# A change to a kernel

A Trainium2 kernel in raw Bass. Each change is traced through the code before it is run; then its result is given, and at the end why.

## The inputs

The reference program's inputs, by name, type and shape:

~~~text
x: float32 [8, 256, 1024]
itok_B_0_2: int32 [8]
itok_B_0_23: int32 [8]
L0_cond_W: float32 [1024, 1024]
L0_cond_lora_A: float32 [5, 1024, 32]
L0_cond_lora_B_w: float32 [1024, 32]
L1_cond_W: float32 [1024, 1024]
L1_cond_b: float32 [1024]
L1_cond_lora_As: float32 [32, 1024, 16]
L1_cond_lora_Bs: float32 [32, 16, 1024]
~~~

## The kernel

This version passes the check below.

~~~python
from contextlib import ExitStack
import concourse.bass as bass
from concourse import mybir
ACT = mybir.ActivationFunctionType
ALU = mybir.AluOpType
BF16 = mybir.dt.bfloat16
F32 = mybir.dt.float32
F32R = mybir.dt.float32r
B, T, D, RA, RB, NL, NS = 8, 256, 1024, 32, 16, 5, 32
S0, S1 = 0.5, 2.0
K = D // 128
H = K // 2
U = RA + RB
NWARM = 7
class Order:
    def __init__(self, names):
        self.names = list(names)
        self.at = {n: i + 1 for i, n in enumerate(self.names)}
        assert len(self.at) == len(self.names)
MO = [4, 5, 6, 7, 0, 1, 2, 3]
M0 = MO[0]
def split_pieces(m):
    return [(0, 256), (256, 512), (512, 1024)] if m == M0 else [(0, 1024)]
def early_loads():
    out = []
    for n, m in enumerate(MO):
        out.append(("C0", m, 0))
        for p in range(len(split_pieces(m))):
            out.append(("A", m, p))
        if n == 2:
            out.append(("B0", 0, 0))
        if n >= 4:
            out.append(("C1", 2 * (n - 4), 0))
            out.append(("C1", 2 * (n - 4) + 1, 0))
    out += [("A1", 0, 0), ("B1", 0, 0)]
    return out
def lora_kernel(nc, xT, w0, w1T, la, lb, las, lbs, bias, i0, i1, out):
    LOADS = early_loads()
    def batch_steps(b):
        if b == 0:
            steps = ["P1", "P2", "P5", "P6", "D", "Ua", "P7", "U", "P3", "P4"]
        else:
            steps = ["P1", "P2", "P6", "P5", "P7", "D", "U", "P3", "P4"]
        return [n for n in steps if n not in ("Ua", "U") or b + 1 < B]
    PO = [4, 0, 5, 1, 6, 2, 7, 3]
    pe_names = (
        [("M1", i) for i in range(K)] + [("GT", c) for c in range(3)] + [("BP", c) for c in range(2)]
        + [("TR", j) for j in range(2)] + [("TB", g, c) for g in range(2) for c in range(2)]
        + [("M2s", m) for m in range(K - 1)] + [("M2", i) for i in PO] + [("U", 0)]
    )
    for b in range(B):
        pe_names += [(n, b + 1) if n == "U" else (n, b) for n in batch_steps(b) if n != "Ua"]
    pe_at = Order(pe_names).at
    def identity(kind, m, p):
        if kind == "A":
            lo, hi = split_pieces(m)[p]
            return [("I", kind, m)] if lo <= 128 * m < hi else []
        return [("I", kind, m)] if (kind, m < 4) in (("C0", True), ("C1", False)) else []
    act_prog, dve_prog = [("TAB",)], [("WM",)] + identity(*LOADS[0])
    for n, (kind, m, p) in enumerate(LOADS):
        if n + 1 < len(LOADS):
            dve_prog += identity(*LOADS[n + 1])
        if (kind, m, p) == ("C0", M0, 0):
            dve_prog.append(("HD", "A", M0, 0))
        if (kind, m, p) != ("A", M0, 0):
            act_prog.append(("H", kind, m, p))
        if kind == "B0":
            act_prog.append(("ZB",))
        dve_prog.append(("L", kind, m, p))
        if kind == "B0":
            dve_prog.append(("LB",))
    for i in range(K):
        act_prog += [("MR", i), ("MH", i)]
        dve_prog.append(("ML", i))
    dve_prog += [("TM",)]
    act_prog += [("TMH",), ("GTS", 0), ("GTS", 1)]
    dve_prog += [("TML",), ("GTS", 2)]
    for c in range(2):
        act_prog.append(("BT", c))
        dve_prog.append(("BR", c))
        act_prog += [("BQ", c, q) for q in (1, 2, 3)]
    for j in range(2):
        act_prog.append(("GR", j))
    for g in range(2):
        for c in range(2):
            dve_prog.append(("RG", g, c))
    def prepare(b):
        act_prog.extend([("aH", b), ("gH", b), ("xH", b, 0), ("xH", b, 1)])
        dve_prog.extend([("aL", b), ("gL", b), ("xL", b, 0), ("xL", b, 1)])
    prepare(0)
    act_prog += [("SH", 0, n) for n in range(1, 5)] + [("RH", 0)]
    dve_prog += [("SL", 0, n) for n in range(1, 5)] + [("RL", 0)]
    act_prog += [("NR", 0), ("NR", 1), ("TH", 1, 0), ("TH", 1, 1), ("NR", 2), ("NR", 3), ("UH", 0)]
    act_prog += [("TH", 1, 2), ("TH", 1, 3)] + [("TH", 2, k) for k in range(H)] + [("E1", 0)]
    dve_prog += [("T1", 0), ("T2", 0), ("T1", 1), ("T2", 1), ("TL", 1, 0), ("TL", 1, 1)]
    dve_prog += [("T1", 2), ("T2", 2), ("T1", 3), ("T2", 3), ("U2", 0), ("UT", 0), ("UL", 0)]
    dve_prog += [("TL", 1, 2), ("TL", 1, 3)] + [("TL", 2, k) for k in range(H)]
    prepare(1)
    act_prog += [("E2", 0)] + [("TH", 3, k) for k in range(H)] + [("NH", k) for k in range(H)]
    dve_prog += [("T3", k) for k in range(H)] + [("TL", 3, k) for k in range(H)]
    act_prog += [("E3", 0), ("UH", 1)] + [("TH", 4, k) for k in range(H)]
    dve_prog += [("C22a", 0)] + [("NL", k) for k in range(H)] + [("TL", 4, k) for k in range(H)]
    act_prog += [("SH", 1, n) for n in range(1, 5)] + [("E4", 0), ("RH", 1)]
    dve_prog += [("C11", 0), ("C22b", 0), ("U2", 1), ("UT", 1), ("UL", 1), ("C12", 0)]
    dve_prog += [("SL", 1, n) for n in range(1, 5)] + [("RL", 1)]
    for b in range(1, B):
        more = b + 1 < B
        act_prog.append(("E1", b))
        dve_prog.append(("C11", b))
        if more:
            prepare(b + 1)
            act_prog.insert(len(act_prog) - 1, ("E2", b))
        else:
            act_prog.append(("E2", b))
        act_prog.append(("E3", b))
        dve_prog += [("C22a", b), ("C22b", b)]
        if more:
            act_prog += [("UH", b + 1)] + [("SH", b + 1, n) for n in range(1, 5)]
            dve_prog += [("U2", b + 1), ("UT", b + 1), ("UL", b + 1)] + [("SL", b + 1, n) for n in range(1, 4)]
        act_prog.append(("E4", b))
        dve_prog.append(("C12", b))
        if more:
            act_prog.append(("RH", b + 1))
            dve_prog += [("SL", b + 1, 4), ("RL", b + 1)]
    act_at, dve_at = Order(act_prog).at, Order(dve_prog).at
    P2BANK = [3, 4, 1, 2, 5, 6, 7, 0]
    XBANK, ZBANK, YBANK, DBANK, UBANK = (6, 1), 7, 0, 3, 5
    ctx = ExitStack()
    with ctx:
        sem = lambda n: ctx.enter_context(nc.semaphore(n))
        base = -(-nc.sbuf_base // 64) * 64
        arena = ctx.enter_context(nc.sbuf_tensor("arena", [128, (nc.sbuf_usable_end - base) // 4 - 16], F32))
        used = [0]
        def at(name, shape, dt, offset):
            return nc.alloc_sbuf_tensor_at(name, [128] + shape, dt, offset=base + offset)
        def region(size):
            o = used[0]
            used[0] += size
            return o
        ABLK, CBLK = 2144 * 4, 4096
        oA = region(K * ABLK)
        oC1 = region(K * CBLK)
        oMA = region(2 * K * 512 * 4)
        oM1 = region(K * 512 * 4)
        oQ = region(62016)
        assert base + used[0] <= nc.sbuf_usable_end - 64
        A = at("A", [K, 2144], F32R, oA)
        C1 = at("C1", [K, 2, 512], F32R, oC1)
        C0 = at("C0", [K, 2, 512], F32R, oQ)
        A1 = at("A1", [2, K, B * RB], F32R, oQ + 32768)
        B1 = at("B1", [2, D], F32R, oQ + 40960)
        rawB1 = at("rawB1", [D], F32, oQ + 49152)
        gts = at("gts", [D], F32, oQ + 49152)
        ZB = at("ZB", [K, 64], F32R, oQ + 53248)
        Tm = at("Tm", [B, RA], F32, oQ + 55296)
        THL = at("THL", [2, B, RA], F32R, oQ + 56320)
        ident = at("ident", [128], F32, oQ + 59392)
        mask = at("mask", [B], F32, oQ + 59904)
        rawA = [at(f"rawA{i}", [D], F32, oMA + 4096 * i) for i in range(4)]
        rawC = [at(f"rawC{i}", [512], F32, oMA + 16384 + 2048 * i) for i in range(4)]
        rawB0 = at("rawB0", [K, RA], F32, oMA + 24576)
        rawA1 = at("rawA1", [B, K, RB], F32, oMA + 25600)
        warm = at("warm", [512], BF16, oM1)
        scrap = at("scrap", [16], F32, oM1 + 1024)
        Brep = at("Brep", [D], F32, oQ + 8192)
        Bt = at("Bt", [D], F32, oQ + 12288)
        MA = at("MA", [2, K, 512], F32R, oMA)
        M1 = at("M1", [K, 512], F32, oM1)
        TT = at("TT", [4, 2, H, 512], F32R, oA)
        N22 = at("N22", [H, 512], F32, oA + 49152)
        M22 = at("M22", [2, H, 512], F32R, oC1 + 16384)
        T2r = at("T2r", [H, 512], F32, oC1 + 16384)
        tmp = at("tmp", [T], F32, oA + 65536)
        Rg = at("Rg", [2, D], F32, oQ)
        R = at("R", [D], F32R, oQ + 8192)
        zo = [at("zo11", [512], F32, oQ + 12288), at("zo12", [512], F32, oQ + 14336),
              at("zo22", [512], F32, oA + 66560), at("zo21", [512], F32, oM1 + 8192)]
        Rraw = at("Rraw", [D], F32, oQ + 16384)
        xraw = at("xraw", [K, T], F32, oQ + 20480)
        STA = [at(f"STA{i}", [T], F32R, oQ + 28672 + 2048 * i) for i in range(2)]
        STB = [at(f"STB{i}", [T], F32R, oQ + 29696 + 2048 * i) for i in range(2)]
        G = at("G", [K, B * RB], F32, oQ + 32768)
        slot = at("slot", [K, 192], F32R, oQ + 36864)
        X1 = at("X1", [2, H, T], F32R, oQ + 43008)
        X2 = [at("X20", [2, H, T], F32R, oQ + 51200), at("X21", [2, H, T], F32R, oM1)]
        rawA0 = at("rawA0", [K, RA], F32, oQ + 59968)
        ones = at("ones", [T], F32, oQ + 60992)
        SH = at("SH", [4, 2, H, 128], F32R, oC1)
        bank = [ctx.enter_context(nc.psum_tensor(f"bank{i}", [128, 512], F32)) for i in range(8)]
        s_pe, s_act, s_dve = sem("s_pe"), sem("s_act"), sem("s_dve")
        s_pool = sem("s_pool")
        d_A = [sem(f"d_A{i}") for i in range(4)]
        d_A0p = [sem(f"d_A0p{i}") for i in range(3)]
        d_C = [sem(f"d_C{i}") for i in range(4)]
        d_B0, d_A1, d_B1, d_bias, d_one = sem("d_lb"), sem("d_las"), sem("d_lbs"), sem("d_bias"), sem("d_one")
        d_x, d_a0, d_R = sem("d_x"), sem("d_a0"), sem("d_R")
        d_z = [sem(f"d_z{i}") for i in range(4)]
        pool_prog = ["id0", "ident", "mk0", "mk1", "mask", "zb", "Rraw", "ones", "slot"]
        pool_prog += [("SA", 0, n) for n in (1, 3, 2, 4)] + [("T4", k) for k in range(H)]
        pool_prog += [("SA", b, n) for b in range(1, B) for n in (1, 3, 2, 4)]
        pool_at = Order(pool_prog).at
        c_index = {}
        for kind, m, _ in LOADS:
            if kind in ("C0", "C1"):
                c_index[kind, m] = len(c_index)
        c_order = sorted(c_index, key=c_index.get)
        def last_a(m):
            return len(split_pieces(m)) - 1
        block = ctx.enter_context(nc.Block())
        @block.gpsimd
        def _(eng):
            eng.memset(ident[:, :], 0.0).then_inc(s_pool, 1)
            eng.wait_ge(s_pool, pool_at["id0"])
            eng.affine_select(out=ident[:, :], in_=ident[:, :], compare_op=ALU.not_equal, fill=1.0, base=0,
                              pattern=[[-1, 128]], channel_multiplier=1).then_inc(s_pool, 1)
            eng.memset(mask[:, :], S0).then_inc(s_pool, 1)
            eng.wait_ge(s_pool, pool_at["mk0"])
            eng.affine_select(out=mask[:, :], in_=mask[:, :], compare_op=ALU.is_ge, fill=0.0, base=0,
                              pattern=[[-RB, B]], channel_multiplier=1).then_inc(s_pool, 1)
            eng.wait_ge(s_pool, pool_at["mk1"])
            eng.affine_select(out=mask[:, :], in_=mask[:, :], compare_op=ALU.is_ge, fill=0.0, base=RB - 1,
                              pattern=[[RB, B]], channel_multiplier=-1).then_inc(s_pool, 1)
            eng.memset(ZB[:, :, 0:RA].bitcast(F32), 0.0).then_inc(s_pool, 1)
            eng.wait_ge(s_pe, pe_at["BP", 0])
            eng.memset(Rraw[:, :], 0.0).then_inc(s_pool, 1)
            for i in range(2):
                eng.memset(STA[i][:, :].bitcast(F32), 0.0)
                eng.memset(STB[i][:, :].bitcast(F32), 0.0)
            eng.memset(ones[:, :], 1.0).then_inc(s_pool, 1)
            eng.wait_ge(s_pe, pe_at["TB", 1, 1])
            eng.memset(slot[:, :, :].bitcast(F32), 0.0).then_inc(s_pool, 1)
            for op in pool_prog[9:]:
                if op[0] == "T4":
                    k = op[1]
                    eng.wait_ge(s_act, act_at["MR", H + k])
                    eng.wait_ge(s_dve, dve_at["T2", k])
                    ins = eng.tensor_tensor(M1[:, H + k, :], M1[:, H + k, :], T2r[:, k, :], ALU.subtract)
                else:
                    _, b, n = op
                    xa1, xa2, xb1, xb2 = (xraw[:, k:k + H, c:c + 128] for c in (0, 128) for k in (0, H))
                    if n == 1:
                        eng.wait_ge(s_dve, dve_at["xL", b, 1])
                        ins = eng.tensor_tensor(xb2, xb1, xb2, ALU.add)
                    elif n == 3:
                        eng.wait_ge(s_pool, pool_at["SA", b, 1])
                        ins = eng.tensor_tensor(xb1, xa1, xb1, ALU.subtract)
                    elif n == 2:
                        eng.wait_ge(s_pool, pool_at["SA", b, 3])
                        ins = eng.tensor_tensor(xa1, xb2, xa1, ALU.subtract)
                    else:
                        eng.wait_ge(s_pool, pool_at["SA", b, 2])
                        ins = eng.tensor_tensor(xa2, xa2, xa1, ALU.subtract)
                ins.then_inc(s_pool, 1)
        def parts(kind, m, p):
            if kind == "A":
                lo, hi = split_pieces(m)[p]
                n = MO.index(m)
                s, v = (d_A0p[p], 16) if m == M0 else (d_A[n % 4], 16 * (n // 4 + (n % 4 != 0)))
                return rawA[n % 4][:, lo:hi], A[:, m, lo:hi], A[:, m, 1088 + lo:1088 + hi], s, v
            if kind in ("C0", "C1"):
                n = c_index[kind, m]
                c = C0 if kind == "C0" else C1
                return rawC[n % 4][:, :], c[:, m, 0, :], c[:, m, 1, :], d_C[n % 4], 16 * (n // 4 + 1)
            if kind == "B0":
                return rawB0[:, :, :], A[:, :, D:D + RA], A[:, :, D + RA:D + 2 * RA], d_B0, 16
            if kind == "A1":
                h, l = (A1[:, x, :, :].rearrange("p k (b r) -> p b k r", b=B) for x in range(2))
                return rawA1[:, :, :, :], h, l, d_A1, 16 * B
            return rawB1[:, :], B1[:, 0, :], B1[:, 1, :], d_B1, 16 * B
        def xhl(b, half, p, k, c):
            return (X1 if half == 0 else X2[b % 2])[:, p, k, c]
        def s_raw(n):
            k, c = {1: (H, 128), 2: (0, 0), 3: (0, 128), 4: (H, 0)}[n]
            return xraw[:, k:k + H, c:c + 128]
        def t_raw(n, k):
            return {1: M1[:, k, :], 2: T2r[:, k, :], 3: bank[P2BANK[k]][:, :], 4: M1[:, H + k, :]}[n]
        @block.sync
        def _(eng):
            def load(kind, m, p):
                if kind == "A":
                    lo, hi = split_pieces(m)[p]
                    n = MO.index(m)
                    if n >= 4:
                        eng.wait_ge(s_dve, dve_at["L", "A", MO[n - 4], last_a(MO[n - 4])])
                    s = d_A0p[p] if m == M0 else d_A[n % 4]
                    eng.dma_start(rawA[n % 4][:, lo:hi], w0[128 * m:128 * (m + 1), lo:hi]).then_inc(s, 16)
                elif kind in ("C0", "C1"):
                    n = c_index[kind, m]
                    if n >= 4:
                        k0, m0 = c_order[n - 4]
                        eng.wait_ge(s_dve, dve_at["L", k0, m0, 0])
                    o = 512 * (kind == "C1")
                    eng.dma_start(rawC[n % 4][:, :], w1T[128 * m:128 * (m + 1), o:o + 512]).then_inc(d_C[n % 4], 16)
                elif kind == "B0":
                    eng.dma_start(rawB0[:, :, :], lb).then_inc(d_B0, 16)
                elif kind == "A1":
                    for b in range(B):
                        eng.dma_start(rawA1[:, b, :, :], las[bass.ds(ia1[b], 1), :, :, :].rearrange(
                            "o p k r -> p (o k) r")).then_inc(d_A1, 16)
                elif kind == "B1":
                    for b in range(B):
                        eng.dma_start(rawB1[RB * b:RB * (b + 1), :], lbs[bass.ds(ia1[b], 1), :, :].rearrange(
                            "o r n -> (o r) n")).then_inc(d_B1, 16)
            ia0, ia1 = [], []
            for n, (kind, m, p) in enumerate(LOADS):
                if kind == "A1":
                    for b in range(B):
                        ia1.append(eng.value_load(i1[0:1, b:b + 1], min_val=0, max_val=NS - 1))
                load(kind, m, p)
            for b in range(B):
                ia0.append(eng.value_load(i0[0:1, b:b + 1], min_val=0, max_val=NL - 1))
            def load_a0(b):
                if b >= 1:
                    eng.wait_ge(s_dve, dve_at["aL", b - 1])
                eng.dma_start(rawA0[:, :, :], la[bass.ds(ia0[b], 1), :, :, :].rearrange(
                    "o p k r -> p (o k) r")).then_inc(d_a0, 16)
            def load_x(b):
                if b >= 1:
                    eng.wait_ge(s_dve, dve_at["SL", b - 1, 4])
                eng.dma_start(xraw[:, :, :], xT[b]).then_inc(d_x, 16)
            def load_r(b):
                g, q = divmod(b, 4)
                if b >= 1:
                    eng.wait_ge(s_dve, dve_at["RL", b - 1])
                for o in (0, 64):
                    eng.dma_start(Rraw[o:o + 32, :], Rg[32 * q:32 * q + 32, g, :]).then_inc(d_R, 16)
                    eng.dma_start(Rraw[o + 32:o + 48, :], lbs[bass.ds(ia1[b], 1), :, :].rearrange(
                        "o r n -> (o r) n")).then_inc(d_R, 16)
            def store(b, i, j, z):
                c = slice(512 * j, 512 * (j + 1))
                eng.dma_start(out[T * b + 128 * i:T * b + 128 * (i + 1), c], zo[z][:, :]).then_inc(d_z[z], 16)
            load_a0(0)
            eng.wait_ge(s_pe, pe_at["BP", 0])
            load_x(0)
            eng.wait_ge(s_pool, pool_at["Rraw"])
            for o in (48, 112):
                eng.dma_start(Rraw[o:o + 1, :], bias).then_inc(d_bias, 16)
            eng.wait_ge(s_pool, pool_at["ones"])
            for i in range(2):
                for o in (48, 112):
                    eng.dma_start(STA[i][o:o + 1, :].bitcast(F32), ones[0:1, :]).then_inc(d_one, 16)
            eng.wait_ge(s_dve, dve_at["RG", 1, 1])
            load_r(0)
            load_x(1)
            load_a0(1)
            for b in range(B):
                if b + 1 < B:
                    load_r(b + 1)
                eng.wait_ge(s_dve, dve_at["C11", b])
                store(b, 0, 0, 0)
                if b + 2 < B:
                    load_a0(b + 2)
                eng.wait_ge(s_dve, dve_at["C22b", b])
                store(b, 1, 1, 2)
                eng.wait_ge(s_dve, dve_at["C12", b])
                store(b, 0, 1, 1)
                if b + 2 < B:
                    load_x(b + 2)
                eng.wait_ge(s_act, act_at["E4", b])
                store(b, 1, 0, 3)
            for i in range(4):
                eng.wait_ge(d_z[i], 16 * B)
        @block.scalar
        def _(eng):
            def copy(o, i, scale=1.0):
                return eng.activation(o, i, ACT.Copy, scale=scale)
            for op in act_prog:
                k = op[0]
                if k == "TAB":
                    eng.wait_ge(s_dve, dve_at["WM",])
                    ins = copy(scrap[:, 8:16], scrap[:, 0:8])
                elif k == "H":
                    _, kind, m, p = op
                    raw, h, _, s, v = parts(kind, m, p)
                    eng.wait_ge(s, v)
                    if ("I", kind, m) in dve_at:
                        lo, hi = split_pieces(m)[p] if kind == "A" else (0, 512)
                        if kind != "A" or lo <= 128 * m < hi:
                            eng.wait_ge(s_dve, dve_at["I", kind, m])
                    ins = copy(h, raw, S1 if kind == "B1" else 1.0)
                elif k == "ZB":
                    eng.wait_ge(s_pool, pool_at["zb"])
                    ins = copy(ZB[:, :, RA:2 * RA], rawB0[:, :, :])
                elif k == "MH":
                    i = op[1]
                    eng.wait_ge(s_pe, pe_at["M1", i])
                    if i == 0:
                        eng.wait_ge(s_dve, dve_at["L", *LOADS[-1]])
                    ins = copy(MA[:, 0, i, :], bank[i][:, :])
                elif k == "MR":
                    eng.wait_ge(s_pe, pe_at["M1", op[1]])
                    ins = copy(M1[:, op[1], :], bank[op[1]][:, :])
                elif k == "TMH":
                    eng.wait_ge(s_dve, dve_at["TM",])
                    ins = copy(THL[:, 0, :, :], Tm[:, :, :])
                elif k == "GTS":
                    c = op[1]
                    eng.wait_ge(s_pe, pe_at["GT", c])
                    ins = copy(gts[:, 352 * c:352 * (c + 1)], bank[c][:, 0:352])
                elif k == "BT":
                    c = op[1]
                    eng.wait_ge(s_pe, pe_at["BP", c])
                    ins = copy(Bt[0:32, 512 * c:512 * (c + 1)], bank[3 + c][32:64, :], S0)
                elif k == "BQ":
                    _, c, q = op
                    n = slice(512 * c, 512 * (c + 1))
                    eng.wait_ge(s_dve, dve_at["BR", c])
                    ins = copy(Brep[32 * q:32 * q + 32, n], Brep[0:32, n])
                elif k == "GR":
                    j = op[1]
                    eng.wait_ge(s_pe, pe_at["TR", j])
                    ins = copy(G[:, 4 * j:4 * j + 4, :].rearrange("p k n -> p (k n)"), bank[1 + j][:, :], S1)
                elif k == "RH":
                    b = op[1]
                    eng.wait_ge(d_bias, 32)
                    eng.wait_ge(d_R, 64 * (b + 1))
                    if b >= 1:
                        eng.wait_ge(s_pe, pe_at["P4", b - 1])
                    ins = copy(R[:, :], Rraw[:, :])
                elif k == "xH":
                    _, b, h = op
                    eng.wait_ge(d_x, 16 * (b + 1))
                    if b == 0:
                        eng.wait_ge(s_pe, pe_at["TB", 1, 1])
                    elif h == 0:
                        eng.wait_ge(s_pe, pe_at["P1", b - 1])
                    elif b == 1:
                        eng.wait_ge(s_dve, dve_at["TL", 1, H - 1])
                    else:
                        eng.wait_ge(s_pe, pe_at["P4", b - 2])
                    ins = copy(xhl(b, h, 0, slice(0, H), slice(0, T)), xraw[:, H * h:H * (h + 1), :])
                elif k == "aH":
                    b = op[1]
                    eng.wait_ge(d_a0, 16 * (b + 1))
                    if b == 0:
                        eng.wait_ge(s_pool, pool_at["slot"])
                    else:
                        eng.wait_ge(s_pe, pe_at["U", b - 1])
                    ins = copy(slot[:, :, 64:64 + RA], rawA0[:, :, :])
                elif k == "gH":
                    b = op[1]
                    if b == 0:
                        eng.wait_ge(s_act, act_at["GR", 1])
                    ins = copy(slot[:, :, 64 + RA:64 + U], G[:, :, RB * b:RB * (b + 1)])
                elif k == "SH":
                    _, b, n = op
                    eng.wait_ge(s_pool, pool_at["SA", b, n])
                    if b == 0:
                        eng.wait_ge(s_pe, pe_at["M2s", 3])
                    else:
                        eng.wait_ge(s_pe, pe_at[{1: "P5", 2: "P6", 3: "P7", 4: "P3"}[n], b - 1])
                    ins = copy(SH[:, n - 1, 0, :, :], s_raw(n))
                elif k == "NR":
                    i = op[1]
                    eng.wait_ge(s_pe, pe_at["M2", H + i])
                    ins = copy(N22[:, i, :], bank[P2BANK[H + i]][:, :])
                elif k == "NH":
                    i = op[1]
                    eng.wait_ge(s_pool, pool_at["T4", i])
                    eng.wait_ge(s_dve, dve_at["TL", 2, i])
                    ins = copy(M22[:, 0, i, :], N22[:, i, :])
                elif k == "TH":
                    _, n, i = op
                    if n == 4:
                        eng.wait_ge(s_pool, pool_at["T4", i])
                        eng.wait_ge(s_dve, dve_at["NL", i])
                    else:
                        eng.wait_ge(s_dve, dve_at[f"T{n}", i])
                    ins = copy(TT[:, n - 1, 0, i, :], t_raw(n, i))
                elif k == "UH":
                    b = op[1]
                    eng.wait_ge(s_pe, pe_at["U", b])
                    if b >= 2:
                        eng.wait_ge(s_pe, pe_at["P4", b - 2])
                    else:
                        eng.wait_ge(d_one, 64)
                    ins = copy(STA[b % 2][0:U, :], bank[UBANK][0:U, 0:T])
                elif k in ("E1", "E2", "E3", "E4"):
                    b = op[1]
                    z = int(k[1]) - 1
                    eng.wait_ge(s_pe, pe_at[("P1", "P6", "P7", "P4")[z], b])
                    if b >= 1:
                        eng.wait_ge(d_z[z], 16 * b)
                    ins = copy(zo[z][:, :], bank[XBANK[b % 2]][:, :])
                ins.then_inc(s_act, 1)
        @block.vector
        def _(eng):
            def rest(o, i, h):
                return eng.tensor_tensor(o, i, h.bitcast(F32), ALU.subtract)
            eye = ident[:, :]
            for op in dve_prog:
                k = op[0]
                if k == "HD":
                    raw, h, _, s, v = parts(*op[1:])
                    eng.wait_ge(s, v)
                    ins = eng.tensor_copy(h, raw)
                elif k == "WM":
                    eng.memset(scrap[:, :], 0.0)
                    ins = eng.memset(warm[:, :], 0.0)
                elif k == "I":
                    _, kind, m = op
                    p = 0
                    if kind == "A":
                        p = [n for n, (lo, hi) in enumerate(split_pieces(m)) if lo <= 128 * m < hi][0]
                    raw, _, _, s, v = parts(kind, m, p)
                    o = (128 * m - (split_pieces(m)[p][0] if kind == "A" else 0)) % (D if kind == "A" else 512)
                    eng.wait_ge(s, v)
                    eng.wait_ge(s_pool, pool_at["ident"])
                    ins = eng.tensor_tensor(raw[:, o:o + 128], raw[:, o:o + 128], eye, ALU.add)
                elif k == "L":
                    _, kind, m, p = op
                    raw, h, l, s, v = parts(kind, m, p)
                    if ("H", kind, m, p) in act_at:
                        eng.wait_ge(s_act, act_at["H", kind, m, p])
                    else:
                        eng.wait_ge(s_dve, dve_at["HD", kind, m, p])
                    if kind == "B1":
                        ins = eng.scalar_tensor_tensor(out=l, in0=raw, scalar=S1, in1=h.bitcast(F32),
                                                       op0=ALU.mult, op1=ALU.subtract)
                    else:
                        ins = rest(l, raw, h)
                elif k == "LB":
                    ins = rest(A[:, :, 1088 + D:1088 + D + RA], rawB0[:, :, :], A[:, :, D:D + RA])
                elif k == "ML":
                    i = op[1]
                    eng.wait_ge(s_act, act_at["MH", i])
                    ins = rest(MA[:, 1, i, :], bank[i][:, :], MA[:, 0, i, :])
                elif k == "TM":
                    eng.wait_ge(s_pe, pe_at["GT", 2])
                    eng.wait_ge(s_pool, pool_at["mask"])
                    ins = eng.tensor_tensor(Tm[:, :, :], bank[2][:, 320:352].unsqueeze(1).to_broadcast([128, B, RA]),
                                            mask[:, :].unsqueeze(2).to_broadcast([128, B, RA]), ALU.mult)
                elif k == "TML":
                    eng.wait_ge(s_act, act_at["TMH",])
                    ins = rest(THL[:, 1, :, :], Tm[:, :, :], THL[:, 0, :, :])
                elif k == "GTS":
                    ins = eng.tensor_copy(gts[:, 704:D], bank[2][:, 0:320])
                elif k == "BR":
                    c = op[1]
                    eng.wait_ge(s_act, act_at["BT", c])
                    ins = eng.scalar_tensor_tensor(out=Brep[0:32, 512 * c:512 * (c + 1)], in0=bank[3 + c][0:32, :],
                                                   scalar=S0, in1=Bt[0:32, 512 * c:512 * (c + 1)],
                                                   op0=ALU.mult, op1=ALU.add)
                elif k == "RG":
                    _, g, c = op
                    eng.wait_ge(s_pe, pe_at["TB", g, c])
                    eng.wait_ge(s_act, act_at["BQ", c, 3])
                    ins = eng.tensor_tensor(Rg[:, g, 512 * c:512 * (c + 1)], bank[(5 + 2 * g + c) % 8][:, :],
                                            Brep[:, 512 * c:512 * (c + 1)], ALU.add)
                elif k == "RL":
                    eng.wait_ge(s_act, act_at["RH", op[1]])
                    ins = rest(R[64:128, :], Rraw[64:128, :], R[64:128, :])
                elif k == "xL":
                    _, b, h = op
                    eng.wait_ge(s_act, act_at["xH", b, h])
                    a = slice(0, H), slice(0, T)
                    ins = rest(xhl(b, h, 1, *a), xraw[:, H * h:H * (h + 1), :], xhl(b, h, 0, *a))
                elif k == "SL":
                    _, b, n = op
                    eng.wait_ge(s_act, act_at["SH", b, n])
                    ins = rest(SH[:, n - 1, 1, :, :], s_raw(n), SH[:, n - 1, 0, :, :])
                elif k == "aL":
                    eng.wait_ge(s_act, act_at["aH", op[1]])
                    ins = rest(slot[:, :, 128:128 + RA], rawA0[:, :, :], slot[:, :, 64:64 + RA])
                elif k == "gL":
                    b = op[1]
                    eng.wait_ge(s_act, act_at["gH", b])
                    ins = rest(slot[:, :, 128 + RA:128 + U], G[:, :, RB * b:RB * (b + 1)], slot[:, :, 64 + RA:64 + U])
                elif k == "T1":
                    i = op[1]
                    eng.wait_ge(s_pe, pe_at["M2", i])
                    eng.wait_ge(s_act, act_at["MR", i])
                    ins = eng.tensor_tensor(M1[:, i, :], bank[P2BANK[i]][:, :], M1[:, i, :], ALU.subtract)
                elif k == "T2":
                    i = op[1]
                    eng.wait_ge(s_act, act_at["NR", i])
                    eng.wait_ge(s_dve, dve_at["T1", i])
                    ins = eng.tensor_tensor(T2r[:, i, :], N22[:, i, :], M1[:, i, :], ALU.subtract)
                elif k == "T3":
                    i = op[1]
                    bk = bank[P2BANK[i]]
                    ins = eng.tensor_tensor(bk[:, :], N22[:, i, :], bk[:, :], ALU.subtract)
                elif k == "TL":
                    _, n, i = op
                    eng.wait_ge(s_act, act_at["TH", n, i])
                    ins = rest(TT[:, n - 1, 1, i, :], t_raw(n, i), TT[:, n - 1, 0, i, :])
                elif k == "NL":
                    i = op[1]
                    eng.wait_ge(s_act, act_at["NH", i])
                    ins = rest(M22[:, 1, i, :], N22[:, i, :], M22[:, 0, i, :])
                elif k == "U2":
                    b = op[1]
                    eng.wait_ge(s_act, act_at["UH", b])
                    ins = eng.tensor_copy(STA[b % 2][64:64 + U, :], bank[UBANK][0:U, 0:T])
                elif k == "UT":
                    ins = rest(tmp[0:U, :], bank[UBANK][0:U, 0:T], STA[op[1] % 2][0:U, :])
                elif k == "UL":
                    b = op[1]
                    eng.wait_ge(s_dve, dve_at["UT", b])
                    ins = eng.tensor_tensor(STB[b % 2][0:U, :], bank[UBANK][64:64 + U, 0:T], tmp[0:U, :], ALU.add)
                elif k in ("C11", "C22a", "C22b", "C12"):
                    b = op[1]
                    z, bk, n = {"C11": (0, ZBANK, "P2"), "C22a": (2, YBANK, "P5"), "C22b": (2, DBANK, "D"),
                                "C12": (1, YBANK, "P3")}[k]
                    eng.wait_ge(s_pe, pe_at[n, b])
                    if k == "C22b":
                        eng.wait_ge(s_dve, dve_at["C22a", b])
                    else:
                        eng.wait_ge(s_act, act_at[("E1", "E2", "E3")[z], b])
                    ins = eng.tensor_tensor(zo[z][:, :], bank[bk][:, :], zo[z][:, :], ALU.add)
                ins.then_inc(s_dve, 1)
        @block.tensor
        def _(eng):
            mm = eng.matmul
            signals = []
            def done(ins, *name):
                signals.append(name)
                ins.then_inc(s_pe, 1)
            eng.wait_ge(s_dve, dve_at["WM",])
            for _ in range(NWARM):
                mm(bank[7][:, :], warm[:, 0:128], warm[:, :], start=True, stop=True)
            AH = lambda m, lo, hi: A[:, m, lo:hi]
            AL = lambda m, lo, hi: A[:, m, 1088 + lo:1088 + hi]
            for m in MO:
                start, stop = m == M0, m == MO[-1]
                eng.wait_ge(s_act, act_at["H", "C0", m, 0])
                for i in range(K):
                    c = slice(128 * i, 128 * (i + 1))
                    p = [n for n, (lo, hi) in enumerate(split_pieces(m)) if lo <= 128 * i < hi][0]
                    first = 128 * i == split_pieces(m)[p][0]
                    if first:
                        if (m, p) == (M0, 0):
                            eng.wait_ge(s_dve, dve_at["HD", "A", m, p])
                        else:
                            eng.wait_ge(s_act, act_at["H", "A", m, p])
                    mm(bank[i][:, :], AH(m, c.start, c.stop), C0[:, m, 0, :], start=start, stop=False)
                    if i == 0:
                        eng.wait_ge(s_dve, dve_at["L", "C0", m, 0])
                    mm(bank[i][:, :], AH(m, c.start, c.stop), C0[:, m, 1, :], start=False, stop=False)
                    if first:
                        eng.wait_ge(s_dve, dve_at["L", "A", m, p])
                    ins = mm(bank[i][:, :], AL(m, c.start, c.stop), C0[:, m, 0, :], start=False, stop=stop)
                    if stop:
                        done(ins, "M1", i)
            eng.wait_ge(s_act, act_at["H", "A1", 0, 0])
            eng.wait_ge(s_dve, dve_at["L", "A1", 0, 0])
            eng.wait_ge(s_dve, dve_at["LB",])
            for c in range(3):
                o = 352 * c
                eng.wait_ge(s_dve, dve_at["ML", c])
                for n, (x, a) in enumerate(((0, AL), (1, AH), (0, AH))):
                    for m in range(K):
                        ins = mm(bank[c][:, 0:352], A1[:, x, m, :], a(m, o, o + 352),
                                 start=(n == 0 and m == 0), stop=(n == 2 and m == K - 1))
                done(ins, "GT", c)
            eng.wait_ge(s_act, act_at["ZB",])
            for c in range(2):
                C = (C0, C1)[c]
                eng.wait_ge(s_dve, dve_at["ML", 3 + c])
                if c == 1:
                    eng.wait_ge(s_dve, dve_at["L", "C1", K - 1, 0])
                for m in range(K):
                    mm(bank[3 + c][0:64, :], A[:, m, D:D + 64], C[:, m, 0, :], start=(m == 0), stop=False)
                    ins = mm(bank[3 + c][0:64, :], ZB[:, m, :], C[:, m, 1, :], start=False, stop=(m == K - 1))
                done(ins, "BP", c)
            eng.wait_ge(s_act, act_at["GTS", 1])
            eng.wait_ge(s_dve, dve_at["GTS", 2])
            for j in range(2):
                for n in range(4):
                    i = 4 * j + n
                    ins = eng.transpose(bank[1 + j][:, 128 * n:128 * (n + 1)], gts[:, 128 * i:128 * (i + 1)], ident[:, :])
                done(ins, "TR", j)
            eng.wait_ge(s_dve, dve_at["TML",])
            eng.wait_ge(s_dve, dve_at["L", "B1", 0, 0])
            eng.wait_ge(s_dve, dve_at["ML", K - 1])
            for g in range(2):
                for c in range(2):
                    bk = bank[(5 + 2 * g + c) % 8]
                    for n, (x, y) in enumerate(((0, 1), (1, 0), (0, 0))):
                        ins = mm(bk[:, :], THL[:, x, 4 * g:4 * g + 4, :].rearrange("p b r -> p (b r)"),
                                 B1[:, y, 512 * c:512 * (c + 1)], start=(n == 0), stop=(n == 2))
                    done(ins, "TB", g, c)
            for m in range(K):
                for i in range(K) if m < K - 1 else PO:
                    bk = bank[P2BANK[i]]
                    if m == 0:
                        if i < 2:
                            eng.wait_ge(s_dve, dve_at["BR", i])
                        elif i < 4:
                            eng.wait_ge(s_act, act_at["GR", i - 2])
                        else:
                            eng.wait_ge(s_dve, dve_at["RG", *divmod(i - 4, 2)])
                    c = (128 * i, 128 * (i + 1))
                    mm(bk[:, :], AH(m, *c), C1[:, m, 0, :], start=(m == 0), stop=False)
                    mm(bk[:, :], AH(m, *c), C1[:, m, 1, :], start=False, stop=False)
                    ins = mm(bk[:, :], AL(m, *c), C1[:, m, 0, :], start=False, stop=(m == K - 1))
                    if m == K - 1:
                        done(ins, "M2", i)
                if m < K - 1:
                    done(ins, "M2s", m)
            TA, TB_ = slice(0, 128), slice(128, 256)
            def low_rank(b, passes=(0, 1)):
                if 0 in passes:
                    eng.wait_ge(s_dve, dve_at["xL", b, 1])
                    eng.wait_ge(s_dve, dve_at["gL", b])
                    if b == 0:
                        eng.wait_ge(s_act, act_at["NR", 0])
                    else:
                        eng.wait_ge(s_dve, dve_at["UL", b - 1])
                for p in passes:
                    for k in range(K):
                        w = slot[:, k, 64:192] if p == 0 else slot[:, k, 0:128]
                        ins = mm(bank[UBANK][:, 0:T], w, xhl(b, k // H, p, k % H, slice(0, T)),
                                 start=(p == 0 and k == 0), stop=(p == 1 and k == K - 1))
                if 1 in passes:
                    done(ins, "U", b)
            def product(bk, x, m, start, lead=None, stop=True):
                for n, (px, pm) in enumerate(((1, 0), (0, 1), (0, 0))):
                    for k in range(H):
                        if lead is not None:
                            lead(n, k)
                        ins = mm(bk[:, :], x(px, k), m(pm, k), start=(start and n == 0 and k == 0),
                                 stop=(stop and n == 2 and k == H - 1), skip_group_check=True)
                return ins
            def delta(bk, b, tok, j, start=False):
                c = slice(512 * j, 512 * (j + 1))
                mm(bk[:, :], STB[b % 2][:, tok], R[:, c], start=start, stop=False, skip_group_check=True)
                return mm(bk[:, :], STA[b % 2][:, tok], R[:, c], start=False, stop=True, skip_group_check=True)
            low_rank(0)
            for b in range(B):
                bX, bZ, bY, bD = bank[XBANK[b % 2]], bank[ZBANK], bank[YBANK], bank[DBANK]
                xa1, xb1 = (lambda p, k, t=t: xhl(b, 0, p, k, t) for t in (TA, TB_))
                xa2, xb2 = (lambda p, k, t=t: xhl(b, 1, p, k, t) for t in (TA, TB_))
                s = {n: (lambda p, k, n=n: SH[:, n - 1, p, k, :]) for n in range(1, 5)}
                tt = {n: (lambda p, k, n=n: TT[:, n - 1, p, k, :]) for n in range(1, 5)}
                def made(n):
                    if b > 0:
                        return None
                    def lead(p, k):
                        if p == 0:
                            eng.wait_ge(s_act, act_at["TH", n, k] if n < 5 else act_at["NH", k])
                        elif p == 1:
                            eng.wait_ge(s_dve, dve_at["TL", n, k] if n < 5 else dve_at["NL", k])
                    return lead
                for step in batch_steps(b):
                    if step == "P1":
                        if b >= 2:
                            eng.wait_ge(s_act, act_at["E4", b - 2])
                        elif b == 0:
                            eng.wait_ge(s_act, act_at["NR", P2BANK.index(XBANK[0]) - H])
                        else:
                            eng.wait_ge(s_dve, dve_at["TL", 3, P2BANK.index(XBANK[1])])
                        ins = product(bX, xa1, lambda p, k: MA[:, p, k, :], True)
                    elif step == "P2":
                        if b >= 1:
                            eng.wait_ge(s_dve, dve_at["C11", b - 1])
                        else:
                            eng.wait_ge(s_act, act_at["NR", P2BANK.index(ZBANK) - H])
                        product(bZ, xa2, lambda p, k: MA[:, p, H + k, :], True, stop=False)
                        eng.wait_ge(s_dve, dve_at["UL", b])
                        eng.wait_ge(s_dve, dve_at["RL", b])
                        ins = delta(bZ, b, TA, 0)
                    elif step == "P6":
                        eng.wait_ge(s_act, act_at["E1", b])
                        eng.wait_ge(s_dve, dve_at["SL", b, 2])
                        ins = product(bX, s[2], tt[2], False, made(2))
                    elif step == "P5":
                        if b >= 1:
                            eng.wait_ge(s_dve, dve_at["C12", b - 1])
                        else:
                            eng.wait_ge(s_act, act_at["NR", P2BANK.index(YBANK) - H])
                        eng.wait_ge(s_dve, dve_at["SL", b, 1])
                        ins = product(bY, s[1], tt[1], True, made(1))
                    elif step == "P7":
                        eng.wait_ge(s_act, act_at["E2", b])
                        eng.wait_ge(s_dve, dve_at["SL", b, 3])
                        ins = product(bX, s[3], tt[3], False, made(3))
                    elif step == "D":
                        if b >= 1:
                            eng.wait_ge(s_dve, dve_at["C22b", b - 1])
                        else:
                            eng.wait_ge(s_dve, dve_at["TL", 3, P2BANK.index(DBANK)])
                        ins = delta(bD, b, TB_, 1, start=True)
                    elif step == "Ua":
                        low_rank(b + 1, (0,))
                        continue
                    elif step == "U":
                        low_rank(b + 1, (1,) if b == 0 else (0, 1))
                        continue
                    elif step == "P3":
                        eng.wait_ge(s_dve, dve_at["C22a", b])
                        eng.wait_ge(s_dve, dve_at["SL", b, 4])
                        product(bY, s[4], lambda p, k: M22[:, p, k, :], False, made(5), stop=False)
                        ins = delta(bY, b, TA, 1)
                    elif step == "P4":
                        eng.wait_ge(s_act, act_at["E3", b])
                        product(bX, xb2, tt[4], False, made(4), stop=False)
                        ins = delta(bX, b, TB_, 0)
                    done(ins, step, b)
            assert signals == [tuple(n) for n in pe_names]
_INS = ["xT", "w0", "w1T", "la", "lb", "las", "lbs", "bias", "i0", "i1"]
def kernel(**inputs):
    import numpy as np
    import concourse.bacc as bacc
    from concourse.bass_utils import run_bass_kernel_spmd
    g = {n: np.asarray(v) for n, v in inputs.items()}
    c = np.ascontiguousarray
    arrays = {
        "xT": c(g["x"].reshape(B, T, K, 128).transpose(0, 3, 2, 1)),
        "w0": c(g["L0_cond_W"]),
        "w1T": c(g["L1_cond_W"].T),
        "la": c(g["L0_cond_lora_A"].reshape(NL, K, 128, RA).transpose(0, 2, 1, 3)),
        "lb": c(g["L0_cond_lora_B_w"].reshape(K, 128, RA).transpose(1, 0, 2)),
        "las": c(g["L1_cond_lora_As"].reshape(NS, K, 128, RB).transpose(0, 2, 1, 3)),
        "lbs": c(g["L1_cond_lora_Bs"]),
        "bias": c(g["L1_cond_b"].reshape(1, D)),
        "i0": c(g["itok_B_0_2"].reshape(1, B)),
        "i1": c(g["itok_B_0_23"].reshape(1, B)),
    }
    nc = bacc.Bacc("TRN2", target_bir_lowering=False, num_devices=1)
    args = [nc.dram_tensor(n, arrays[n].shape, mybir.dt.from_np(arrays[n].dtype), kind="ExternalInput").ap()
            for n in _INS]
    out = nc.dram_tensor("out", (B * T, D), F32, kind="ExternalOutput").ap()
    lora_kernel(nc, *args, out)
    r = run_bass_kernel_spmd(nc, [arrays], core_ids=[0])
    return r.results[0]["out"].reshape(B, T, D)
~~~

## The check

Each version is built for the chip and then run in the instruction-level simulator with its race detector on. The run must end, and the outputs must be finite and agree with the reference within bounds. A version can fail by a data race, a semaphore race, a deadlock, NaN or inf, wrong values, a read of memory that it has not written, or a refusal by the build. The simulator fills memory that was never written with NaN and refuses most reads of bytes that still belong to an earlier tile. The race detector takes semaphore waits and drains, with what follows from them, as order. Queue order serves between TensorE's matmuls and transposes, except in the row-tile case below; on another engine it does not order a compute instruction's write after an earlier compute instruction's read, whatever the distance. It also counts as data races, when nothing orders them, two engines on one PSUM bank and 32-partition quadrant, reads included; two matmuls from different row tiles of one tiling mode into one bank and quadrant; and two Pool instructions in which different Q7 cores both read or both write the same 16 partitions, the cores being counted from each operand's start partition. A wait on an engine's compute instruction covers its earlier compute instructions. Most reads of SBUF or PSUM bytes last written under another tensor's name are refused, padding included.

## Change 1, to the kernel above

~~~diff
--- before.py
+++ after.py
@@ -39,8 +39,10 @@
     def batch_steps(b):
         if b == 0:
             steps = ["P1", "P2", "P5", "P6", "D", "Ua", "P7", "U", "P3", "P4"]
+        elif b + 1 < B:
+            steps = ["P1", "P2", "P6", "P5", "P7", "D", "U", "P3", "P4"]
         else:
-            steps = ["P1", "P2", "P6", "P5", "P7", "D", "U", "P3", "P4"]
+            steps = ["P1", "P5", "P6", "D", "P7", "P2", "P3", "P4"]
         return [n for n in steps if n not in ("Ua", "U") or b + 1 < B]
     PO = [4, 0, 5, 1, 6, 2, 7, 3]
     pe_names = (
@@ -106,14 +108,16 @@
     for b in range(1, B):
         more = b + 1 < B
         act_prog.append(("E1", b))
-        dve_prog.append(("C11", b))
         if more:
+            dve_prog.append(("C11", b))
             prepare(b + 1)
             act_prog.insert(len(act_prog) - 1, ("E2", b))
         else:
             act_prog.append(("E2", b))
         act_prog.append(("E3", b))
         dve_prog += [("C22a", b), ("C22b", b)]
+        if not more:
+            dve_prog.append(("C11", b))
         if more:
             act_prog += [("UH", b + 1)] + [("SH", b + 1, n) for n in range(1, 5)]
             dve_prog += [("U2", b + 1), ("UT", b + 1), ("UL", b + 1)] + [("SL", b + 1, n) for n in range(1, 4)]
@@ -780,6 +784,9 @@
                             eng.wait_ge(s_dve, dve_at["C22b", b - 1])
                         else:
                             eng.wait_ge(s_dve, dve_at["TL", 3, P2BANK.index(DBANK)])
+                        if b == B - 1:
+                            eng.wait_ge(s_dve, dve_at["UL", b])
+                            eng.wait_ge(s_dve, dve_at["RL", b])
                         ins = delta(bD, b, TB_, 1, start=True)
                     elif step == "Ua":
                         low_rank(b + 1, (0,))
~~~

### Trace

1. The diff, hunk by hunk.
- Hunk 1: TensorE order for b=7 goes from P1,P2,P6,P5,P7,D,P3,P4 to P1,P5,P6,D,P7,P2,P3,P4. It touches banks X=1, Z=7, Y=0, D=3 and the `s_pe` counts through `pe_names`.
- Hunk 2: `("C11", 7)` moves behind C22a and C22b in `dve_prog`. It touches zo[0], bank 7 and the `s_dve` counts.
- Hunk 3: step D at b=7 gains `s_dve` waits on UL 7 and RL 7. It touches STA[1], STB[1] and R.

2. Counts. `pe_names` and the tensor loop both use `batch_steps(b)`, so the assert on `signals` holds. For b=1..6, `more` is true and C11 is still appended before `prepare`, so those trips are unchanged. For b=7 each name appears once. No buffer, shape or operand is new.

3. Queues at b=7.
- PE: P1,P5,P6,D,P7,P2,P3,P4.
- ACT: E1,E2,E3,E4.
- DVE: C22a,C22b,C11,C12.
- SP: wait C11, store zo[0]; wait C22b, store zo[2]; wait C12, store zo[1]; wait E4, store zo[3].

4. Is there a cycle?
- P1 waits for E4 5. E1 waits for P1 and `d_z[0]>=112`. P5 waits for C12 6 and SL 7,1. P6 waits for E1 and SL 7,2.
- D waits for C22b 6, UL 7 and RL 7, all queued in trip 6. RL 7 needs RH 7, which needs P4 6 and `d_R>=512`. `load_r(7)` is issued at the top of SP trip 6.
- E2 waits for P6 and `d_z[1]>=112`. P7 waits for E2. P2 waits for C11 6. E3 waits for P7 and `d_z[2]>=112`.
- C22a waits for P5 and E3, C22b for D, C11 for P2 and E1. P3 waits for C22a, which needs only P7 and earlier steps.
- P4 waits for E3, C12 for P3 and E2, E4 for P4.
- The `d_z` values of 112 come from stores of batch 6, which wait only on batch 6 work. Every edge points backwards, so the run ends.

5. The accumulations. Bank 1 still sees P1 (start), E1, P6, E2, P7, E3, P4, E4, each pair joined by the waits above. Bank 0 sees P5 (start), C22a, P3, C12. Bank 7 holds P2 alone and bank 3 holds D alone. Each start falls in its own bank, and the Trainium skill, "PSUM — Partial Sum Buffer", says a first matmul clears bits only in the bank it writes. The sums are those of the old order.

6. Bank reuse.
- P5 7 writes bank 0 after `dve_at["C12", b - 1]`.
- D 7 writes bank 3 after C22b 6, and P2 7 writes bank 7 after C11 6.
- C11 7 reads bank 7 after `pe_at["P2", 7]`, with no later writer.

7. Which waits of P2 used to cover P5, P6 and D, which now run before it?
- P1 reads X1 and MA. `low_rank(7)` in trip 6 waited for xL 7,1, and P1 has not moved.
- P5 reads SH[0] behind `dve_at["SL", b, 1]`; SL waited for SH on ACT, so both halves are written. P6 and P7 are covered by SL 7,2 and SL 7,3. TT was complete in batch 0.
- D reads STB[1], STA[1] and R. UL 7 covers U2 7, which waited for UH 7. RL 7 waited for RH 7. The added lines supply exactly the order that P2 gave before.
- P2 keeps its own waits, and reads X2[1], written by xH/xL 7,1. No batch 9 overwrites it.

8. DVE neighbours. The queue runs C12 6, SL 7,4, RL 7, C22a 7, C22b 7, C11 7, C12 7. Does a read-modify-write of zo lack order?
- C22a updates zo[2] after E3 7, which waited for store 6 by `d_z[2]`. C22b waits on `dve_at["C22a", b]`.
- C11 updates zo[0] after `act_at["E1", 7]`, which waited for `d_z[0]`. C12 updates zo[1] after E2 7.
- The three buffers sit at oQ+12288, oQ+14336 and oA+66560, 2048 bytes each, and are disjoint.

9. Who waits on C11 7? Only SP, since there is no P2 8. Its first store now starts later. The wait on C22b is then already met, because C22b precedes C11 on DVE and a wait covers earlier instructions. Each `d_z[i]` has one store in flight and reaches 128.

10. Do waits of batch-8 preparation use the PE names of batch 7? `prepare(8)`, SH 8 and RH 8 are not emitted. SH 7 waits on P5, P6, P7 and P3 of batch 6, whose order is unchanged.

11. No fault was found. The riskiest moved access is D's read of R, STA[1] and STB[1] ahead of P2, closed by `eng.wait_ge(s_dve, dve_at["UL", b])` and `dve_at["RL", b]`. The version should pass.

Verdict before the run: it passes the check (chance of passing: 95 in 100).

### Result

The version passed the check. It also gave the right result on a Trainium2 chip.

## Why change 1 passed

A near version failed with a data race:

~~~text
RaceCondition: Single-core race (core 0)
READ(R_83) without proper synchronization with prior op WRITE(R_83) which is DVE instruction #222, but this READ is only synchronized with DVE instructions through #220.
Prior Instruction I-1680 : DVE TensorTensor wait:S[s_act]>=191 out=[dt.float32r@R_83_set+65536:[[1024, 64], [1, 1024]]] in=[dt.float32@Rraw_88_set+65536:[[1024, 64], [1, 1024]], dt.float32@R_83_set+65536:[[1024, 64], [1, 1024]]] op=AluOpType.subtract  update:S[s_dve]++1
[cut]
~~~

From that version to this one:

~~~diff
--- before.py
+++ after.py
@@ -785,4 +785,7 @@
                         else:
                             eng.wait_ge(s_dve, dve_at["TL", 3, P2BANK.index(DBANK)])
+                        if b == B - 1:
+                            eng.wait_ge(s_dve, dve_at["UL", b])
+                            eng.wait_ge(s_dve, dve_at["RL", b])
                         ins = delta(bD, b, TB_, 1, start=True)
                     elif step == "Ua":
~~~

The new order for b=7 puts D ahead of P2. P2 held TensorE's waits on UL and RL, and they also covered D. D's `delta` reads `R[:, c]`, whose partitions 64 to 127 are rewritten by RL, so D needs its own wait: `eng.wait_ge(s_dve, dve_at["RL", b])` under `if b == B - 1:`.

The near version lacks that block. Its message names the writer: a DVE subtract into R_83 over 64 partitions, waiting on `s_act>=191`. `("RH", 1)` is position 107 in `act_prog` and each trip adds 14, so 107 + 6×14 = 191 is RH 7 and the writer is RL 7.

`("RL", 1)` is position 125 in `dve_prog` and each trip adds 16, giving 221. The unsignalled `scrap` memset makes it #222. Two back, #220 is C12 6, which P5 7 waits for. The reader is cut from the message, but in the code D is the only step of batch 7 that reads R before P2's wait on RL 7.

UL 7 precedes C12 6 on VectorE, so P5's wait already covers it; the RL wait is the one that decides. A version with the RL wait alone was not run.

The rule comes from the message and from the Trainium skill, "Trainium Architecture — The Big Picture": engines are ordered only through semaphores.

The trace in hindsight. Step 7 decided it by listing what P2's waits had covered and finding D's read of R behind the added RL wait; step 11 named that read as the riskiest. The near version's race on R_83 confirms it. Step 7 gave the UL and RL waits equal weight, although P5's wait on C12 6 already covers UL 7. The values 112, 512 and 128 recount correctly. The pass settles step 4's question of a cycle and step 5's sums. No step rested on left-out lines or a guess.

To carry over. When steps on one engine's queue are reordered, list the semaphore waits of each step that moves later and check every step that now runs ahead of it. Each buffer such a step reads needs a wait that reaches its last writer on the other engine.
